# Kernel tail: signalling of the last chunk's scatter-adds, regrouping of the final layernorm tiles, and an early Sqrt on the scalar engine

A Trainium2 kernel in raw Bass, reviewed for correctness before it was run.

## The reference

~~~python
import numpy as np
import jax
import jax.numpy as jnp
def _softmax(x, axis=-1):
    return jax.nn.softmax(x, axis=axis)
def _gelu(x):
    return jax.nn.gelu(x, approximate=True)
def _silu(x):
    return jax.nn.silu(x)
def _sigmoid(x):
    return jax.nn.sigmoid(x)
def _layernorm(x, axis=-1, eps=1e-05):
    m = jnp.mean(x, axis=axis, keepdims=True)
    v = jnp.var(x, axis=axis, keepdims=True)
    return (x - m) / jnp.sqrt(v + eps)
def _scatter_add(tgt, idx, src, axis=0):
    return tgt.at[idx].add(src)
def _segment_sum(src, seg, n):
    return jax.ops.segment_sum(src, seg, n)
kernel_name = 'mk_gnn_ffn_d1_gnn_r8_03ea4a'
def setup_inputs(seed: int=0):
    np.random.seed(seed)
    _w = jnp.asarray
    def _rec_inputs():
        import jax
        import jax.numpy as jnp
        _gk = jax.random.key(seed)
        x = -0.0003019 + 1 * jax.random.normal(jax.random.fold_in(_gk, 1), (1250, 1024), jnp.float32)
        src = jax.random.randint(jax.random.fold_in(_gk, 2), (20000,), 0, 1250, jnp.int32)
        dst = jax.random.randint(jax.random.fold_in(_gk, 3), (20000,), 0, 1250, jnp.int32)
        _o = jnp.argsort(dst, stable=True)
        src = src[_o]
        dst = dst[_o]
        return (x, src, dst)
    x, src, dst = _rec_inputs()
    def _L0_gnn_setup():
        import jax, jax.numpy as jnp
        import numpy as np
        N = 2500
        E = 40000
        D_IN = 1024
        D_OUT = 1024
        key = jax.random.key(seed)
        k1, k2, k3, k4 = jax.random.split(key, 4)
        x = jax.random.normal(k1, (N, D_IN), dtype=jnp.float32)
        edge_index = jax.random.randint(k2, (2, E), 0, N, dtype=jnp.int64)
        W = jax.random.normal(k3, (D_OUT, D_IN), dtype=jnp.float32) * (1.0 / np.sqrt(D_IN))
        b = jax.random.normal(k4, (D_OUT,), dtype=jnp.float32) * 0.01
        return {'x': x, 'edge_index': edge_index, 'W': W, 'b': b}
    _L0_gnn_all = _L0_gnn_setup()
    _L0_gnn_in = {k: v for k, v in _L0_gnn_all.items() if k in ('W', 'b')}
    del _L0_gnn_all
    def _L0_ffn_setup():
        import jax, jax.numpy as jnp
        import numpy as np
        B, S, H = (8, 1024, 1024)
        FF = 512
        E = 8
        TOP_K = 2
        LN_EPS = 1e-12
        def _layernorm(x, w, b):
            mu = jnp.mean(x, axis=-1, keepdims=True)
            var = jnp.mean(jnp.square(x - mu), axis=-1, keepdims=True)
            return (x - mu) * jax.lax.rsqrt(var + LN_EPS) * w + b
        key = jax.random.key(seed)
        ks = jax.random.split(key, 8)
        sc_h = 1.0 / np.sqrt(H)
        sc_ff = 1.0 / np.sqrt(FF)
        return {'hidden_states': jax.random.normal(ks[0], (B, S, H), jnp.float32), 'router_w': jax.random.normal(ks[1], (E, H), jnp.float32) * sc_h, 'router_b': jnp.zeros((E,), jnp.float32), 'w1': jax.random.normal(ks[2], (E, FF, H), jnp.float32) * sc_h, 'b1': jax.random.normal(ks[3], (E, FF), jnp.float32) * 0.01, 'w2': jax.random.normal(ks[4], (E, H, FF), jnp.float32) * sc_ff, 'b2': jax.random.normal(ks[5], (E, H), jnp.float32) * 0.01, 'ln_w': jnp.ones((H,), jnp.float32), 'ln_b': jnp.zeros((H,), jnp.float32)}
    _L0_ffn_all = _L0_ffn_setup()
    _L0_ffn_in = {k: v for k, v in _L0_ffn_all.items() if k in ('router_w', 'router_b', 'w1', 'b1', 'w2', 'b2', 'ln_w', 'ln_b')}
    del _L0_ffn_all
    return {'x': x, 'src': src, 'dst': dst, 'L0_gnn_W': _L0_gnn_in['W'], 'L0_gnn_b': _L0_gnn_in['b'], 'L0_ffn_router_w': _L0_ffn_in['router_w'], 'L0_ffn_router_b': _L0_ffn_in['router_b'], 'L0_ffn_w1': _L0_ffn_in['w1'], 'L0_ffn_b1': _L0_ffn_in['b1'], 'L0_ffn_w2': _L0_ffn_in['w2'], 'L0_ffn_b2': _L0_ffn_in['b2'], 'L0_ffn_ln_w': _L0_ffn_in['ln_w'], 'L0_ffn_ln_b': _L0_ffn_in['ln_b']}
def reference(x, src, dst, L0_gnn_W, L0_gnn_b, L0_ffn_router_w, L0_ffn_router_b, L0_ffn_w1, L0_ffn_b1, L0_ffn_w2, L0_ffn_b2, L0_ffn_ln_w, L0_ffn_ln_b):
    import jax
    import jax.numpy as jnp
    def _L0_gnn_ref(x, edge_index, W, b):
        import jax, jax.numpy as jnp
        import numpy as np
        N = 2500
        E = 40000
        D_IN = 1024
        D_OUT = 1024
        num_nodes = x.shape[0]
        self_idx = jnp.arange(num_nodes, dtype=edge_index.dtype)
        ei = jnp.concatenate([edge_index, jnp.stack([self_idx, self_idx], axis=0)], axis=1)
        row, col = (ei[0], ei[1])
        h = jnp.einsum('nd,od->no', x, W) + b
        deg = jnp.zeros((num_nodes,), dtype=h.dtype).at[row].add(1.0)
        deg_inv_sqrt = deg ** (-0.5)
        norm = deg_inv_sqrt[row] * deg_inv_sqrt[col]
        msg = norm[:, None] * h[col]
        out = jax.ops.segment_sum(msg, row, num_segments=num_nodes)
        return out
    def _L0_ffn_ref(hidden_states, router_w, router_b, w1, b1, w2, b2, ln_w, ln_b):
        import jax, jax.numpy as jnp
        import numpy as np
        B, S, H = (8, 1024, 1024)
        FF = 512
        E = 8
        TOP_K = 2
        LN_EPS = 1e-12
        def _layernorm(x, w, b):
            mu = jnp.mean(x, axis=-1, keepdims=True)
            var = jnp.mean(jnp.square(x - mu), axis=-1, keepdims=True)
            return (x - mu) * jax.lax.rsqrt(var + LN_EPS) * w + b
        b, s, h = hidden_states.shape
        flat = hidden_states.reshape(-1, h)
        logits = flat @ router_w.T + router_b
        topk_vals, topk_idx = jax.lax.top_k(logits, TOP_K)
        topk_w = jax.nn.softmax(topk_vals, axis=-1)
        out = jnp.zeros_like(flat)
        n_exp = w1.shape[0]
        for e in range(n_exp):
            cw = jnp.sum(jnp.where(topk_idx == e, topk_w, 0.0), axis=-1)
            y = jax.nn.gelu(flat @ w1[e].T + b1[e], approximate=False)
            y = y @ w2[e].T + b2[e]
            out = out + y * cw[:, None]
        out = out.reshape(b, s, h) + hidden_states
        return _layernorm(out, ln_w, ln_b)
    edge_index = jnp.stack([src, dst])
    x = x + _L0_gnn_ref(_layernorm(x, axis=-1), edge_index, L0_gnn_W, L0_gnn_b)
    x = x + _L0_ffn_ref(_layernorm(x, axis=-1)[None], L0_ffn_router_w, L0_ffn_router_b, L0_ffn_w1, L0_ffn_b1, L0_ffn_w2, L0_ffn_b2, L0_ffn_ln_w, L0_ffn_ln_b)[0]
    return x
_drawn_inputs = setup_inputs
def setup_inputs(seed=0):
    import zlib
    import numpy as np
    out = dict(_drawn_inputs(seed))
    spreads = {'L0_ffn_router_b': (0.0, 0.1), 'L0_ffn_ln_w': (1.0, 0.2), 'L0_ffn_ln_b': (0.0, 0.1)}
    factors = {'L0_gnn_b': 2.852, 'L0_ffn_b1': 24.252, 'L0_ffn_b2': 8.0}
    for name, (base, spread) in spreads.items():
        noise = np.random.default_rng([zlib.crc32(name.encode()), seed]).standard_normal(out[name].shape)
        drawn = base * np.exp(spread * noise) if base else spread * noise
        out[name] = jnp.asarray(drawn.astype(out[name].dtype))
    for name, factor in factors.items():
        out[name] = (out[name] * factor).astype(out[name].dtype)
    return out
~~~

## The kernel before

This version passed the check below.

Parts that the change does not touch are left out, as marked.

~~~python
from contextlib import ExitStack
import concourse.bass as bass
from concourse import mybir
from concourse.alu_op_type import AluOpType as ALU
F32 = mybir.dt.float32
F16 = mybir.dt.float16
F8 = mybir.dt.float8e4
I32 = mybir.dt.int32
U32 = mybir.dt.uint32
ACT = mybir.ActivationFunctionType
AXX = mybir.AxisListType.X
ds = bass.ds
P = 128
N = 1250
NT = -(-N // P)
NP = NT * P
D = 1024
DK = D // P
HALF = 512
E = 20000
EP = P
ET = -(-E // EP)
BIG = 1000.0
NE = 8
FF = 512
FK = FF // P
PIECES = 8
STAGES = 4
NW = 4 * NT
WD = P // 4
WK = NT * WD
MAIN = 5
RING = 16
EXTRA = 2
ETP = ET + MAIN + EXTRA
NSTEP = -(-(ET - MAIN) // EXTRA)
SPLIT = 4096
WORD = 20
NWORD = NW // WORD
OHW = P + WK
COUNT_GROUPS = (0, 1, 2, 3), (4, 5, 6, 7), (8, 9)
NG = len(COUNT_GROUPS)
PART_1, PART_2 = (0, 1), (2,)
STEP_BLOCKS = (0, 1), (2, 3), (4,), (5,), (6,), (7,), (8,), (9,)
NORM_GROUPS = (0,), (1,), (2, 3, 4, 5), (6, 7, 8, 9)
QUARTERS = 4
AGAIN = 4
WSCALE = 256.0
EPS1 = 1e-5
EPS2 = 1e-12
CT = 3
CH = CT * P
CPE = -(-N // CH)
CAP = CPE * CH
NROW = NP + CH
MAXC = NE + 2 * N // CH + 2
EXACT16 = 2048
RANGE_CONSTS, PE_CONSTS, EDGE_CONSTS, ALL_CONSTS = 4, 7, 8, 15
LAST_GROUPS = (0, 1, 2, 3), (4, 5, 6, 7), (8, 9)
ACT_TILES = (0, 1), (4, 5), (8,)
ADDED = LAST_GROUPS[0]
WHOLE = LAST_GROUPS[1] + LAST_GROUPS[2]
BASE = 336
CPT = CAP // P
BIG_STEPS = (EXACT16 // EP - 1 - MAIN) // EXTRA + 1
assert NWORD * WORD == NW and (MAIN + (BIG_STEPS - 1) * EXTRA) * EP < EXACT16
assert CPE & (CPE - 1) == 0
FIRST = 0, 1
FIRST_CH = len(FIRST) * P
FIRST_TILES = 7
PLAN = 32
EARLY = 4
W2AT = DK * FF
WB = 2 * PIECES * D
LO = PIECES * D
class Steps:
    def __init__(self, eng, sem):
        self.eng, self.sem, self.base, self.k = eng, sem, 0, 0
    def enter(self, base):
        self.base, self.k = base, 0
    def did(self, ins):
        self.k += 1
        ins.then_inc(self.sem, 1)
# ... lines 84 to 88 left out
def build(nc, x, src, dst, dst_rows, wst, b, router_w, router_b, b1, b2, ln_w, ln_b,
          x2_rows, cw_rows, acc_rows, slot_table, out):
    ctx = ExitStack()
    with ctx:
        def sb(name, shape, dt):
            return ctx.enter_context(nc.sbuf_tensor(name, shape, dt))
        def sem(name):
            return ctx.enter_context(nc.semaphore(name))
# ... lines 97 to 250 left out
        b2_row = [wbuf1[:, 2 * PIECES * D + i * 2 * D:2 * PIECES * D + (i + 1) * 2 * D].bitcast(F32) for i in range(2)]
        fin = [wbuf0[:, r * 2 * D:(r + 1) * 2 * D].bitcast(F32) if r < PIECES
               else stage[:, (r - PIECES) * D:(r - PIECES + 1) * D] for r in range(NT)]
        stats5 = oh_all[:, 0:NT * 12].rearrange("p (r s) -> p r s", s=12)
        mv5 = cw2[:, 0:2 * NT].rearrange("p (r s) -> p r s", s=2)
        sum5, minus5, square5 = [cw[:, i * NT:(i + 1) * NT] for i in range(3)]
        var5, std5, rstd5, q5 = [cw2[:, (2 + i) * NT:(3 + i) * NT] for i in range(4)]
        e_hi = [w[:, 0:PIECES * D] for w in (wbuf0, wbuf1)]
        e_lo = [w[:, PIECES * D:2 * PIECES * D] for w in (wbuf0, wbuf1)]
# ... lines 260 to 262 left out
        XT_AT = 2 * (NT - 2) * D
# ... lines 264 to 269 left out
        ps = ctx.enter_context(nc.psum_tensor("ps", [P, 8 * HALF], F32))
# ... lines 271 to 309 left out
        dis_done = sem("dis_done")
        down_done = sem("down_done")
        down_read = sem("down_read")
        dst_rows_in = sem("dst_rows_in")
        dve_step = sem("dve_step")
        dve_step3 = sem("dve_step3")
        dve_step4 = sem("dve_step4")
        dve_step5 = sem("dve_step5")
        e_lo_done = sem("e_lo_done")
        edges_in = sem("edges_in")
        finished = sem("finished")
        first_done = sem("first_done")
        first_hi_done = sem("first_hi_done")
        first_lo_done = sem("first_lo_done")
        gap_done = sem("gap_done")
        gap_exp = sem("gap_exp")
        gelu_done = sem("gelu_done")
        hs_hi_done = sem("hs_hi_done")
        hs_lo_done = sem("hs_lo_done")
        ids_in = sem("ids_in")
        last_adds = sem("last_adds")
        lin_done = sem("lin_done")
        lin_read = sem("lin_read")
        lnb_in = sem("lnb_in")
        mask_done = sem("mask_done")
        needs_done = sem("needs_done")
        onehot_done = sem("onehot_done")
        onehot_used = sem("onehot_used")
        out_added = sem("out_added")
        out_no_done = sem("out_no_done")
        out_stored = sem("out_stored")
        plans_done = sem("plans_done")
        pool_step4 = sem("pool_step4")
        raw_done = sem("raw_done")
        raw_read = sem("raw_read")
        ranges2_done = sem("ranges2_done")
        ranges_done = sem("ranges_done")
        rank_done = sem("rank_done")
        router_done = sem("router_done")
        rows_added = sem("rows_added")
        rstd5_done = sem("rstd5_done")
        rw_hi_done = sem("rw_hi_done")
        rw_lo_done = sem("rw_lo_done")
        scaled = sem("scaled")
        scattered = sem("scattered")
        scattered_first = sem("scattered_first")
# ... lines 356 to 371 left out
        w_scaled = sem("w_scaled")
        weighed = sem("weighed")
        x0_in = sem("x0_in")
        x1_in = sem("x1_in")
        x1b_done = sem("x1b_done")
        x2_first_stored = sem("x2_first_stored")
        x2_stored = sem("x2_stored")
# ... lines 379 to 397 left out
        gathered = [sem(f"gathered{i}") for i in range(CT)]
        added = [sem(f"added{i}") for i in range(CT)]
        extra_done = sem("extra_done")
        extra_used = sem("extra_used")
# ... lines 402 to 404 left out
        def settle(eng):
            eng.sem_inc(carrier, 1)
        def stored(eng, r):
            eng.wait_ge(x2_first_stored, 16 * min(r, FIRST_TILES))
# ... lines 409 to 419 left out
        def _(pool):
# ... lines 421 to 466 left out
            def add_lnb(r):
                rs = slice(r * D, (r + 1) * D)
                pool.wait_ge(xn_done, NT + r + 1)
                g.tensor_tensor(t[:, rs], t[:, rs], b_row[:], ALU.add).then_inc(x1b_done, 1)
            def gather_first(i, ids, tiles):
                g.indirect_dma_start(out=gx0[i], out_offset=None, in_=x2_rows[0:CH + tiles * P, :],
                                     in_offset=bass.IndirectOffsetOnAxis(ap=ids[:, i:i + 1].bitcast(U32), axis=0)
                                     ).then_inc(gathered[i], 16)
            pool.wait_ge(lnb_in, 16)
            pool.wait_ge(consts_in, 16 * 5)
            for r in range(NT + 2):
                if r < NT - 1:
                    xs_lo(NT + r)
                if 2 <= r:
# ... lines 481 to 487 left out
                    for n in range(2):
                        c = 2 * (r - 2) + n
                        g.indirect_dma_start(out=slot_table, out_offset=bass.IndirectOffsetOnAxis(
                            ap=slots[:, c:c + 1].bitcast(U32), axis=0), in_=token_no[:, r - 2:r - 1],
                            in_offset=None).then_inc(scattered_first if r - 2 < FIRST_TILES else scattered, 16)
                if 2 <= r < NT:
                    split_lo(PIECES + r - 2, e_hi[0], e_lo[0])
# ... lines 495 to 519 left out
            def chunk(c, ahead=None, last=False):
                if isinstance(c, int):
# ... lines 522 to 529 left out
                    chunk_ids(0, ids_out)
                else:
                    st4.enter(3 * c if last else 3 * c + 1)
                    for i in range(CT):
                        pool.wait_ge(added[i], 16 * c)
                    pool.sem_inc(rows_added, 1)
                    if last:
                        pool.sem_inc(last_adds, 1)
                    chunk_ids(c, ids_out)
                if ahead is not None:
                    for i in range(CT):
                        pool.wait_ge(gathered[i], 16 * c + 32)
                    pool.wait_ge(x4_done, DK * c + DK)
                    settle(pool)
                    chunk_ids(c + 2, ids)
                    gather(ahead)
                for i in range(CT):
                    pool.wait_ge(y_ready, CT * c + (i + 1))
                    settle(pool)
                    g.indirect_dma_start(out=acc_rows, out_offset=bass.IndirectOffsetOnAxis(
                        ap=ids_out[:, i:i + 1].bitcast(U32), axis=0), in_=y_out[i], in_offset=None,
                        compute_op=ALU.add).then_inc(added[i], 16)
                    if last and i:
                        pool.wait_ge(added[i - 1], 16 * c + 16)
                        pool.sem_inc(last_adds, 1)
                if not last:
                    pool.wait_ge(cw_copied, c + 1)
                    settle(pool)
                    chunk_ids(c + 1, ids_weights)
                    gather_weights(ids_weights)
                else:
                    pool.wait_ge(added[CT - 1], 16 * c + 16)
                    pool.sem_inc(last_adds, 1)
            last_1 = pool.value_load(lasts_i[0:1, 1:2], min_val=NE - 2, max_val=MAXC - 4)
            last_2 = pool.value_load(lasts_i[0:1, 2:3], min_val=NE - 3, max_val=MAXC - 5)
            chunk(0, gx0)
            with pool.Fori(0, last_2 // 2) as pair:
                chunk(pair * 2 + 1, gx)
                chunk(pair * 2 + 2, gx0)
            with pool.If(last_2 % 2):
                chunk(last_2, gx)
            chunk(last_1)
            chunk(c_last, last=True)
            g.iota(out_no, [[P, NT]], base=0, channel_multiplier=1).then_inc(out_no_done, 1)
            pool.wait_ge(out_no_done, 1)
            pool.wait_ge(out_stored, 16 * len(ADDED))
            for r in ADDED:
                pool.wait_ge(scaled, r + 1)
                g.indirect_dma_start(out=out, out_offset=bass.IndirectOffsetOnAxis(
                    ap=out_no[:, r:r + 1].bitcast(U32), axis=0), in_=fin[r], in_offset=None,
                    compute_op=ALU.add).then_inc(out_added, 16)
            pool.wait_ge(out_added, 16 * len(ADDED))
        @block.sync
        def _(sp):
# ... lines 584 to 623 left out
            for r in range(NT):
# ... lines 625 to 627 left out
                sp.wait_ge(xs_done, NT + r + 1)
                sp.dma_start(x2_rows[rows, :], xs.bitcast(F32)).then_inc(x2_first_stored if r < FIRST_TILES else x2_stored, 16)
                if r == FIRST_TILES + 1:
                    sp.wait_ge(scattered_first, 16 * 2 * FIRST_TILES)
                    sp.dma_start(ids_first[:], slot_table_v[:, 0, 0:len(FIRST)]).then_inc(ids_in, 16)
                if 2 <= r:
                    piece(PIECES + STAGES + r - 2, True)
            sp.wait_ge(cw_done, 1)
            sp.dma_start(cw_rows[CH:, :].rearrange("(r p) e -> p r e", p=P),
                         cw[:].rearrange("p (r e) -> p r e", e=NE)).then_inc(cw_stored, 16)
            sp.wait_ge(scattered, 16 * 2 * (NT - FIRST_TILES))
            sp.dma_start(ids[:], slot_table_v[:, 0, 0:CT]).then_inc(ids_in, 16)
            sp.dma_start(slot_ids_v, slot_table_v).then_inc(table_loaded, 16)
            pieces = wst.rearrange("i q p d -> (i q) p d")
            with sp.Fori(PIECES // STAGES * 2 + 1, (NE + 1) * PIECES // STAGES) as u:
                for s in range(STAGES):
                    sp.wait_ge(e_lo_done, u * STAGES + (s - STAGES + 1 - 2 * PIECES))
                    sp.dma_start(stage[:, s * D:(s + 1) * D], pieces[ds(u * STAGES + s, 1)].rearrange("o p d -> (o p) d")
                                 ).then_inc(stage_in[s], 16)
            sp.wait_ge(x1b_done, NT)
            for r in ADDED:
                sp.dma_start(out[r * P:(r + 1) * P, :], t[:, r * D:(r + 1) * D]).then_inc(out_stored, 16)
            sp.wait_ge(e_lo_done, (NE - 1) * PIECES)
            sp.wait_ge(needs_done, 1)
            for r in range(NT):
                sp.wait_ge(last_adds, sp.value_load(needs[0:1, r:r + 1], min_val=1, max_val=CT + 1))
                settle(sp)
                sp.dma_start(fin[r], acc_rows[CH + r * P:CH + (r + 1) * P, :]).then_inc(fin_in[r], 16)
            for n, r in enumerate(WHOLE):
                sp.wait_ge(finished, n + 1)
                sp.dma_start(out[r * P:(r + 1) * P, :], fin[r]).then_inc(out_stored, 16)
            sp.wait_ge(out_stored, 16 * NT)
        @block.scalar
        def _(act):
            a = nc.scalar
            scaled_of = Steps(act, w_scaled)
            def split_hi(q, hi):
                s, j = q % STAGES, q % PIECES
                piece = stage[:, s * D:(s + 1) * D]
                act.wait_ge(stage_in[s], (q // STAGES) * 16 + 16)
                scaled_of.link(a.activation(piece, piece, ACT.Copy, scale=WSCALE))
                a.activation(hi[:, j * D:(j + 1) * D], piece, ACT.Copy).then_inc(w_hi_done, 1)
            def sqrt_var(r):
                act.wait_ge(var_done, len(NORM_GROUPS) + r + 1)
                a.activation(std[:, 1:2], std[:, 0:1], ACT.Sqrt).then_inc(std_done, 1)
            def weight_hi(q):
                act.wait_ge(stage_in[q % STAGES], (q // STAGES) * 16 + 16)
                a.activation(w_hi[:, q * D:(q + 1) * D], stage[:, q % STAGES * D:(q % STAGES + 1) * D], ACT.Copy,
                             scale=WSCALE).then_inc(w_hi_done, 1)
            def norm_std(n):
                cs = slice(NORM_GROUPS[n][0], NORM_GROUPS[n][-1] + 1)
                act.wait_ge(var_done, n + 1)
                a.activation(std5[:, cs], var5[:, cs], ACT.Sqrt).then_inc(std_done, 1)
            def xs_hi(m):
                act.wait_ge(xn_done, m + 1)
                if m:
                    act.wait_ge(xt_done, m)
                a.activation(xs[:, 0:D], xn, ACT.Copy).then_inc(xs_hi_done, 1)
            def raw_out(w):
                m, j = w // 4, w % 4
# ... lines 688 to 691 left out
                with act.If(big):
                    if m >= 2:
                        act.wait_ge(raw_lo_done, m - 1)
                    a.activation(raw32, strip, ACT.Copy).then_inc(raw32_done, 1)
                a.activation(hi, strip, ACT.Copy).then_inc(raw_read, 1)
            def count_hi(m, groups):
                for g in groups:
                    his = COUNT_GROUPS[g]
                    q, at = NG * m + g, m * NP + his[0] * P
                    act.wait_ge(count_done, q + 1)
                    a.activation(ct_hi[:, at:at + len(his) * P], count_ps[q % 2][:, 0:len(his) * P], ACT.Copy
                                 ).then_inc(count_hi_read, 1)
            def xt_hi(m):
                act.wait_ge(xt_done, m + 1)
                a.activation(xt[:, m % 2 * 2 * D:m % 2 * 2 * D + D], xt_ps, ACT.Copy).then_inc(xt_hi_done, 1)
            def h_out(m, lin_ps=lin_ps):
                act.wait_ge(lin_done, m + 1)
                a.activation(t[:, m * D:(m + 1) * D], lin_ps, ACT.Copy, scale=1.0 / WSCALE).then_inc(lin_read, 1)
            act.wait_ge(consts_done, RANGE_CONSTS + 1)
            a.activation(hold[:, 1:2], span[:, 7:8], ACT.Sqrt)
            act.wait_ge(b_in, 16)
            a.activation(bias2[0:1, :], bias_row, ACT.Copy, scale=WSCALE).then_inc(bias_hi_done, 1)
            weight_hi(0)
            norm_std(0)
# ... lines 716 to 761 left out
            act.wait_ge(deg_summed, 1)
            a.activation(deg_s[:], deg_f[:], ACT.Sqrt).then_inc(deg_sqrt, 1)
            act.wait_ge(spare_in, 1 + 16 * 3 * CT)
            act.wait_ge(dis_done, 1)
            def hs_hi(m):
                a.activation(hs[:, ds(m * 2 * D, D)], t[:, ds(m * D, D)], ACT.Copy,
                             scale=dis[:, ds(m, 1)]).then_inc(hs_hi_done, 1)
            act.wait_ge(lin_read, NT - 1)
            for m in range(NT - 1):
# ... lines 771 to 774 left out
            act.wait_ge(consts_in, 16 * 5)
            a.activation(rw_hi[:], rw[:], ACT.Copy, scale=WSCALE).then_inc(rw_hi_done, 1)
            for r in range(NT + 1):
                if r >= 1:
                    act.wait_ge(x2t_done, r)
                    act.wait_ge(router_done, r - 1)
                    a.activation(x2t[:, 0:D], x2t_ps, ACT.Copy).then_inc(x2t_hi_done, 1)
                if r < NT:
                    sqrt_var(r)
                    act.wait_ge(xn_done, NT + r + 1)
                    act.wait_ge(x2t_done, r)
                    stored(act, r)
                    a.activation(xs[:, 0:D], xn, ACT.Copy).then_inc(xs_hi_done, 1)
                if 2 <= r < NT:
                    split_hi(PIECES + r - 2, e_hi[0])
# ... lines 790 to 799 left out
            act.dma_start(b2_row[0], b2[0:1, :].rearrange("o d -> (o d)").partition_broadcast(P)).then_inc(b2_in[0], 16)
            act.sem_inc(gelu_done, FK)
            def turned(c, j, at=0):
                act.wait_ge(x4_done, c * DK + (j + 1))
                a.activation(x4[:, j * 2 * CH + at:(2 * j + 1) * CH], x4_ps[j % 2][:, at:], ACT.Copy
                             ).then_inc(x4_hi_done, 1)
            def piece_hi(e, j, split):
                s = j % STAGES
                act.wait_ge(stage_in[s], (e + 2) * (16 * PIECES // STAGES) + 16 * (j // STAGES + 1))
                a.activation(split[:, j * D:(j + 1) * D], stage[:, s * D:(s + 1) * D], ACT.Copy,
                             scale=WSCALE).then_inc(w_hi_done, 1)
            for j in range(2, DK):
                first_turned(j)
# ... lines 813 to 817 left out
            for j in range(DK):
                turned(0, j, FIRST_CH)
            def chunk(c, e, split, first=False, last=False):
                if split is not None and not first:
                    for j in range(EARLY):
                        piece_hi(e, j, split)
                for f in range(FK):
                    act.wait_ge(up_done, c * FK + (f + 1))
                    settle(act)
                    a.activation(y32[:, f * CH:(f + 1) * CH], up_ps[f], ACT.Gelu, bias=b1t[:, ds(e * FK + f, 1)],
                                 scale=1.0 / WSCALE).then_inc(gelu_done, 1)
                if last:
                    return
                for j in range(DK):
                    turned(c + 1, j)
                    if split is not None and 2 <= j < 2 + PIECES - EARLY:
                        piece_hi(e, EARLY + j - 2, split)
            def next_bias(e, h, c0):
# ... lines 836 to 838 left out
            def expert(e, h, split):
                plan = act.value_load(plans[0:1, ds(e, 1)], min_val=0, max_val=PLAN ** 2 * 4 - 1)
                c0, c1 = plan // (4 * PLAN), plan // 4 % PLAN
                act.wait_ge(down_done, c0 * (2 * CT) + 1)
                if isinstance(e, int) and e == NE - 1:
                    settle(act)
                    c_last = act.value_load(last_chunk[:], min_val=NE - 1, max_val=MAXC - 3)
                    with act.If(c_last > c0):
                        with act.Fori(c0, c_last) as c:
                            chunk(c, e, None)
                    chunk(c_last, e, None, last=True)
                else:
                    next_bias(e, h, c0)
                    chunk(c0, e, split)
# ... lines 853 to 858 left out
                with act.Fori(1, end_first) as c:
                    chunk(c, 0, None)
            act.wait_ge(plans_done, 1)
            expert(1, 1, e_hi[0])
            with act.Fori(1, NE // 2 - 1) as pair:
                for h in range(2):
                    expert(pair * 2 + h, h, e_hi[1 - h])
            expert(NE - 2, 0, e_hi[1])
            expert(NE - 1, 1, None)
            st5 = Steps(act, act_step5)
            junk = [gx[i][:, 0:D] for i in range(2)]
            def sums_of(n):
                for r in ACT_TILES[n]:
                    act.wait_ge(fin_in[r], 16)
                    st5.link(a.activation(junk[0], fin[r], ACT.Copy, accum_out=sum5[:, r:r + 1]))
                    st5.link(a.activation(minus5[:, r:r + 1], sum5[:, r:r + 1], ACT.Copy, scale=-1.0 / D))
                    st5.did(a.activation(junk[1], fin[r], ACT.Square, bias=minus5[:, r:r + 1],
                                         accum_out=square5[:, r:r + 1]))
                st5.wait()
                cs = slice(ACT_TILES[n][0], ACT_TILES[n][-1] + 1)
                a.activation(square5[:, cs], square5[:, cs], ACT.Copy, scale=1.0 / D).then_inc(square5_done, 1)
            sums_of(0)
            for n, tiles in enumerate(LAST_GROUPS):
                cs = slice(tiles[0], tiles[-1] + 1)
                act.wait_ge(var5_done, n + 1)
                a.activation(std5[:, cs], var5[:, cs], ACT.Sqrt).then_inc(std5_done, 1)
                if n + 1 < len(ACT_TILES):
                    sums_of(n + 1)
                if tiles[0] not in ADDED:
                    continue
                act.wait_ge(rstd5_done, n + 1)
                for r in tiles:
                    act.wait_ge(weighed, r + 1)
                    a.activation(fin[r], fin[r], ACT.Copy, scale=rstd5[:, r:r + 1]).then_inc(scaled, 1)
        @block.vector
        def _(dve):
            v = nc.vector
            step = Steps(dve, dve_step)
            def newton(r, x, q, steps):
                steps.link(v.tensor_tensor(q, r, x, ALU.mult))
                steps.link(v.tensor_tensor(q, q, r, ALU.mult))
                steps.link(v.tensor_scalar(q, q, -0.5, 1.5, ALU.mult, ALU.add))
                return v.tensor_tensor(r, r, q, ALU.mult)
            def newton_col(r, x, q, steps):
                steps.link(v.tensor_scalar(q, r, x, r, ALU.mult, ALU.mult))
                steps.link(v.tensor_scalar(q, q, -0.5, 1.5, ALU.mult, ALU.add))
                return v.tensor_scalar(r, r, q, None, ALU.mult)
            def carry_wait(col):
                v.tensor_copy(hold[:, 0:1], col)
            def layernorm_stats(xm, eps, steps):
                steps.did(v.bn_stats(stats[:, 0:6], xm[0]))
                steps.did(v.bn_stats(stats[:, 6:12], xm[1]))
                steps.wait()
                carry_wait(stats[:, 0:1])
                steps.link(v.bn_aggr(mv[:], stats[:]))
# ... lines 914 to 924 left out
            def norm_rstd(n):
                cs = slice(NORM_GROUPS[n][0], NORM_GROUPS[n][-1] + 1)
                dve.wait_ge(std_done, n + 1)
                step.link(v.reciprocal(rstd5[:, cs], std5[:, cs]))
                step.link(newton(rstd5[:, cs], var5[:, cs], q5[:, cs], step))
            def xn_of(m):
                v.tensor_scalar(xn, t[:, m * D:(m + 1) * D], mv5[:, m, 0:1], rstd5[:, m:m + 1],
                                ALU.subtract, ALU.mult).then_inc(xn_done, 1)
            def xs_lo(m):
# ... lines 934 to 1263 left out
            def add_lnb(r):
                rs = ds(r * D, D)
                v.tensor_tensor(t[:, rs], t[:, rs], b_row[:], ALU.add).then_inc(x1b_done, 1)
            def piece_lo(e, j, split):
                hi, lo = split
# ... lines 1269 to 1287 left out
            v.tensor_copy(plans[:], plans_f[:]).then_inc(plans_done, 1)
            def chunk(c, e, h, split, first=False, last=False):
                st4.enter(c * LINKS4)
                if split is not None and not first:
# ... lines 1292 to 1305 left out
                for i in range(CT):
                    for n in range(2):
# ... lines 1308 to 1319 left out
                        if split is not None and 1 <= k <= PIECES - EARLY:
                            piece_lo(e, EARLY + k - 1, split)
                if last:
                    return
                dve.wait_ge(y_ready, c * CT + CT)
                v.tensor_copy(hold[:, 1:2], hold[:, 0:1]).then_inc(y_ready_b2, 1)
                if split is not None and not first:
                    add_lnb(e)
                    for r, at in ((0, 1), (NT - 3, NE - 2)):
                        if isinstance(e, int) and e == at:
                            add_lnb(r)
            LINKS4 = FK
            def expert(e, h, pair, split):
                plan = dve.value_load(plans[0:1, ds(e, 1)], min_val=0, max_val=PLAN ** 2 * 4 - 1)
                c0, c1 = plan // (4 * PLAN), plan // 4 % PLAN
                dve.wait_ge(b2_in[h], pair * 16 + 16)
                if isinstance(e, int) and e == NE - 1:
                    settle(dve)
                    c_last = dve.value_load(last_chunk[:], min_val=NE - 1, max_val=MAXC - 3)
                    with dve.If(c_last > c0):
                        with dve.Fori(c0, c_last) as c:
                            chunk(c, e, h, None)
                    chunk(c_last, e, h, None, last=True)
                else:
                    chunk(c0, e, h, split)
                    with dve.If(c1 > c0 + 1):
# ... lines 1346 to 1367 left out
            def weigh(r):
                by_act = any(r in pair for pair in ACT_TILES)
                mean, centre = (minus5[:, r:r + 1], ALU.add) if by_act else (mv5[:, r, 0:1], ALU.subtract)
                v.scalar_tensor_tensor(fin[r], fin[r], mean, lnw_row[:], centre, ALU.mult).then_inc(weighed, 1)
            for n, tiles in enumerate(LAST_GROUPS):
                own = tiles
                if n < len(ACT_TILES):
                    own = tiles[len(ACT_TILES[n]):]
                cs = slice(own[0], own[-1] + 1)
                for r in own:
                    dve.wait_ge(fin_in[r], 16)
                    st5.did(v.bn_stats(stats5[:, r, 0:6], fin[r][:, 0:HALF]))
                    st5.did(v.bn_stats(stats5[:, r, 6:12], fin[r][:, HALF:D]))
                st5.wait()
                for r in own:
                    st5.did(v.bn_aggr(mv5[:, r, :], stats5[:, r, :]))
                st5.wait()
                ins = v.tensor_scalar(var5[:, cs], mv5[:, cs, 1], EPS2, None, ALU.add)
                if n < len(ACT_TILES):
                    st5.did(ins)
                    cs = slice(tiles[0], own[0])
                    dve.wait_ge(square5_done, n + 1)
                    ins = v.tensor_scalar(var5[:, cs], square5[:, cs], EPS2, None, ALU.add)
                    st5.wait()
                ins.then_inc(var5_done, 1)
                cs = slice(tiles[0], tiles[-1] + 1)
                for r in tiles[:-1]:
                    weigh(r)
                dve.wait_ge(std5_done, n + 1)
                dve.wait_ge(var5_done, n + 1)
                st5.link(v.reciprocal(rstd5[:, cs], std5[:, cs]))
                newton(rstd5[:, cs], var5[:, cs], q5[:, cs], st5).then_inc(rstd5_done, 1)
                weigh(tiles[-1])
                if tiles[0] in WHOLE:
                    dve.wait_ge(x1b_done, NT)
                    dve.wait_ge(rstd5_done, n + 1)
                    for r in tiles:
                        dve.wait_ge(weighed, r + 1)
                        v.scalar_tensor_tensor(fin[r], fin[r], rstd5[:, r:r + 1], t[:, r * D:(r + 1) * D],
                                               ALU.mult, ALU.add).then_inc(finished, 1)
        @block.tensor
        def _(pe):
            mm = nc.tensor.matmul
            pe.wait_ge(consts_done, PE_CONSTS)
            pe.wait_ge(spans_cols, 1)
            for i, vv in enumerate((first_v, last_v)):
                for h in range(2):
                    ins = nc.tensor.transpose(misc_ps[:, (2 * i + h) * P:(2 * i + h + 1) * P], vv[:, h, :], ident[:])
            ins.then_inc(spans_tr, 1)
            pe.wait_ge(spans_n, 1)
            mm(misc_ps[0:1, 0:NW], span[0:NW, 5:6], tri[0:NW, :], start=True, stop=True)
            mm(misc_ps[0:1, NW:2 * NW], span[0:NW, 5:6], ident[0:NW, 0:NW], start=True, stop=True)
            mm(misc_ps[0:1, 2 * NW:3 * NW], span[0:NW, 3:4], ident[0:NW, 0:NW], start=True,
               stop=True).then_inc(spans_ps, 1)
            def transposed(out, rows):
                for j in range(DK):
                    for h in range(2):
                        ins = mm(out[:, j * P:(j + 1) * P], rows[:, h * D + j * P:h * D + (j + 1) * P], ident16[:],
# ... lines 1426 to 1476 left out
            def linear(m, quarter, out=lin_ps):
                if quarter == 0:
                    pe.wait_ge(xt_lo_done, m + 1)
                    if m and out is lin_ps:
                        pe.wait_ge(lin_read, m)
                per = 2 * DK // QUARTERS
# ... lines 1483 to 1585 left out
            def rank(r):
# ... lines 1587 to 1597 left out
                ins.then_inc(rank_done, 1)
            def turn_first(j, tiles):
                for i in tiles:
                    if j == 0:
# ... lines 1602 to 1650 left out
            def up_rest(c, w):
                pe.wait_ge(x4_lo_done, c * DK + (DK + 2))
                def step(j):
                    for f in range(FK):
# ... lines 1655 to 1659 left out
                        mm(o, wbufs[:, ws], x_lo, start=False, stop=False, skip_group_check=True)
                        mm(o, wbufs[:, ws_lo], x_hi, start=False, stop=not first, skip_group_check=True)
                step(0)
                with pe.Fori(1, DK) as j:
                    step(j)
            def down(c, w, last=False):
                if not last:
                    turn4(c + 1, 0)
                    turn4(c + 1, 1)
                for i in range(CT):
                    for n in range(2):
# ... lines 1671 to 1680 left out
                        ins.then_inc(down_done, 1)
                        if not last:
                            turn4(c + 1, k + 2)
            def half_of(c):
# ... lines 1685 to 1701 left out
            pe.wait_ge(slots_done, NT)
            for j in range(2):
                turn_first(j, range(len(FIRST), CT)).then_inc(x4_done, 1)
            up(0, 0, first=FIRST_CH)
            pe.wait_ge(chunks_done, 1)
            pe.wait_ge(plans_done, 1)
            c_last = pe.value_load(last_chunk[:], min_val=NE - 1, max_val=MAXC - 3)
            with pe.Fori(0, c_last) as c:
                weights_ready(chunk_downs, c)
                down(c, half_of(c))
                e = pe.value_load(chunk_at[0:1, ds(c + 1, 1)], min_val=0, max_val=NE * CPE - 1) // CPE
                w = e % 2 * WB
                plan = pe.value_load(plans[0:1, ds(e, 1)], min_val=0, max_val=PLAN ** 2 * 4 - 1)
                pe.wait_ge(gelu_done, c * FK + 2 * FK)
                settle(pe)
                weights_ready(chunk_ups, c + 1)
                with pe.If(plan % 4):
                    up_rest(c + 1, w)
                up(c + 1, w, BASE)
            weights_ready(chunk_downs, c_last)
            down(c_last, half_of(c_last), True)
def kernel(x, src, dst, L0_gnn_W, L0_gnn_b, L0_ffn_router_w, L0_ffn_router_b, L0_ffn_w1, L0_ffn_b1, L0_ffn_w2,
           L0_ffn_b2, L0_ffn_ln_w, L0_ffn_ln_b):
    import numpy as np
    import concourse.bacc as bacc
    from concourse.bass_utils import run_bass_kernel_spmd
    x = np.asarray(x)
    xp = np.zeros((NP, D), np.float32)
    xp[:N] = x
    src, dst = np.asarray(src), np.asarray(dst)
    def edge_tiles(a, behind):
        rows = np.full((ET * EP,), behind, a.dtype)
        rows[:E] = a
        return rows.reshape(ET, EP)
    wst = np.zeros((NE + 1, PIECES, P, D), np.float32)
    wst[0] = np.asarray(L0_gnn_W).T.reshape(PIECES, P, D)
    w1 = np.asarray(L0_ffn_w1).transpose(0, 2, 1).reshape(NE, DK // 2, 2, P, FF)
    wst[1:, :DK // 2] = w1.transpose(0, 1, 3, 2, 4).reshape(NE, DK // 2, P, D)
    wst[1:, DK // 2:] = np.asarray(L0_ffn_w2).transpose(0, 2, 1).reshape(NE, FK, P, D)
    arrays = {
        "x": xp,
        "src": np.ascontiguousarray(edge_tiles(src, -1).T),
        "dst": np.ascontiguousarray(edge_tiles(dst, -1).T),
# ... lines 1745 to 1756 left out
    args = {k: nc.dram_tensor(k + "_in", a.shape, mybir.dt.from_np(a.dtype), kind="ExternalInput").ap()
            for k, a in arrays.items()}
    y = nc.dram_tensor("out_dram", (NP, D), F32, kind="ExternalOutput").ap()
    scratch = {
        "x2_rows": nc.dram_tensor("x2_rows", (NROW, D), F32).ap(),
        "cw_rows": nc.dram_tensor("cw_rows", (NROW, NE), F32).ap(),
        "acc_rows": nc.dram_tensor("acc_rows", (NROW, D), F32).ap(),
        "slot_table": nc.dram_tensor("slot_table", (NE * CAP, 1), I32).ap(),
# ... lines 1765 to 1769 left out
~~~

## The change

The tail should start sooner after the last expert chunk. Pool no longer stops between the three final scatter-adds to report each one. Each add gets its own semaphore in `last_added`, and SP and PE, idle by then, turn those completions into counts on `last_adds`. The ten output tiles are regrouped as 3, 4 and 3 to match the order in which their rows become final, with ACT taking two tiles of statistics per group. A dummy Sqrt after the last Gelu brings in the Sqrt table before the real one is needed.

~~~diff
--- before.py
+++ after.py
@@ -55,12 +55,12 @@
 NROW = NP + CH
 MAXC = NE + 2 * N // CH + 2
 EXACT16 = 2048
 RANGE_CONSTS, PE_CONSTS, EDGE_CONSTS, ALL_CONSTS = 4, 7, 8, 15
-LAST_GROUPS = (0, 1, 2, 3), (4, 5, 6, 7), (8, 9)
-ACT_TILES = (0, 1), (4, 5), (8,)
-ADDED = LAST_GROUPS[0]
-WHOLE = LAST_GROUPS[1] + LAST_GROUPS[2]
+LAST_GROUPS = (0, 1, 2), (3, 4, 5, 6), (7, 8, 9)
+ACT_TILES = (0, 1), (3, 4), (7, 8)
+ADDED = LAST_GROUPS[0] + LAST_GROUPS[1][:1]
+WHOLE = LAST_GROUPS[1][1:] + LAST_GROUPS[2]
 BASE = 336
 CPT = CAP // P
 BIG_STEPS = (EXACT16 // EP - 1 - MAIN) // EXTRA + 1
 assert NWORD * WORD == NW and (MAIN + (BIG_STEPS - 1) * EXTRA) * EP < EXACT16
@@ -327,8 +327,9 @@
         hs_hi_done = sem("hs_hi_done")
         hs_lo_done = sem("hs_lo_done")
         ids_in = sem("ids_in")
         last_adds = sem("last_adds")
+        last_added = [sem(f"last_added{i}") for i in range(CT)]
         lin_done = sem("lin_done")
         lin_read = sem("lin_read")
         lnb_in = sem("lnb_in")
         mask_done = sem("mask_done")
@@ -547,20 +548,14 @@
                     pool.wait_ge(y_ready, CT * c + (i + 1))
                     settle(pool)
                     g.indirect_dma_start(out=acc_rows, out_offset=bass.IndirectOffsetOnAxis(
                         ap=ids_out[:, i:i + 1].bitcast(U32), axis=0), in_=y_out[i], in_offset=None,
-                        compute_op=ALU.add).then_inc(added[i], 16)
-                    if last and i:
-                        pool.wait_ge(added[i - 1], 16 * c + 16)
-                        pool.sem_inc(last_adds, 1)
+                        compute_op=ALU.add).then_inc(last_added[i] if last else added[i], 16)
                 if not last:
                     pool.wait_ge(cw_copied, c + 1)
                     settle(pool)
                     chunk_ids(c + 1, ids_weights)
                     gather_weights(ids_weights)
-                else:
-                    pool.wait_ge(added[CT - 1], 16 * c + 16)
-                    pool.sem_inc(last_adds, 1)
             last_1 = pool.value_load(lasts_i[0:1, 1:2], min_val=NE - 2, max_val=MAXC - 4)
             last_2 = pool.value_load(lasts_i[0:1, 2:3], min_val=NE - 3, max_val=MAXC - 5)
             chunk(0, gx0)
             with pool.Fori(0, last_2 // 2) as pair:
@@ -648,8 +643,10 @@
             for r in ADDED:
                 sp.dma_start(out[r * P:(r + 1) * P, :], t[:, r * D:(r + 1) * D]).then_inc(out_stored, 16)
             sp.wait_ge(e_lo_done, (NE - 1) * PIECES)
             sp.wait_ge(needs_done, 1)
+            sp.wait_ge(last_added[0], 16)
+            sp.sem_inc(last_adds, 1)
             for r in range(NT):
                 sp.wait_ge(last_adds, sp.value_load(needs[0:1, r:r + 1], min_val=1, max_val=CT + 1))
                 settle(sp)
                 sp.dma_start(fin[r], acc_rows[CH + r * P:CH + (r + 1) * P, :]).then_inc(fin_in[r], 16)
@@ -876,21 +873,21 @@
                                          accum_out=square5[:, r:r + 1]))
                 st5.wait()
                 cs = slice(ACT_TILES[n][0], ACT_TILES[n][-1] + 1)
                 a.activation(square5[:, cs], square5[:, cs], ACT.Copy, scale=1.0 / D).then_inc(square5_done, 1)
+            a.activation(hold[:, 1:2], hold[:, 0:1], ACT.Sqrt)
             sums_of(0)
             for n, tiles in enumerate(LAST_GROUPS):
                 cs = slice(tiles[0], tiles[-1] + 1)
                 act.wait_ge(var5_done, n + 1)
                 a.activation(std5[:, cs], var5[:, cs], ACT.Sqrt).then_inc(std5_done, 1)
                 if n + 1 < len(ACT_TILES):
                     sums_of(n + 1)
-                if tiles[0] not in ADDED:
-                    continue
-                act.wait_ge(rstd5_done, n + 1)
                 for r in tiles:
-                    act.wait_ge(weighed, r + 1)
-                    a.activation(fin[r], fin[r], ACT.Copy, scale=rstd5[:, r:r + 1]).then_inc(scaled, 1)
+                    if r in ADDED:
+                        act.wait_ge(rstd5_done, n + 1)
+                        act.wait_ge(weighed, r + 1)
+                        a.activation(fin[r], fin[r], ACT.Copy, scale=rstd5[:, r:r + 1]).then_inc(scaled, 1)
         @block.vector
         def _(dve):
             v = nc.vector
             step = Steps(dve, dve_step)
@@ -1397,12 +1394,12 @@
                 dve.wait_ge(var5_done, n + 1)
                 st5.link(v.reciprocal(rstd5[:, cs], std5[:, cs]))
                 newton(rstd5[:, cs], var5[:, cs], q5[:, cs], st5).then_inc(rstd5_done, 1)
                 weigh(tiles[-1])
-                if tiles[0] in WHOLE:
-                    dve.wait_ge(x1b_done, NT)
-                    dve.wait_ge(rstd5_done, n + 1)
-                    for r in tiles:
+                for r in tiles:
+                    if r in WHOLE:
+                        dve.wait_ge(x1b_done, NT)
+                        dve.wait_ge(rstd5_done, n + 1)
                         dve.wait_ge(weighed, r + 1)
                         v.scalar_tensor_tensor(fin[r], fin[r], rstd5[:, r:r + 1], t[:, r * D:(r + 1) * D],
                                                ALU.mult, ALU.add).then_inc(finished, 1)
         @block.tensor
@@ -1719,8 +1716,11 @@
                     up_rest(c + 1, w)
                 up(c + 1, w, BASE)
             weights_ready(chunk_downs, c_last)
             down(c_last, half_of(c_last), True)
+            for i in range(1, CT):
+                pe.wait_ge(last_added[i], 16)
+                pe.sem_inc(last_adds, 1)
 def kernel(x, src, dst, L0_gnn_W, L0_gnn_b, L0_ffn_router_w, L0_ffn_router_b, L0_ffn_w1, L0_ffn_b1, L0_ffn_w2,
            L0_ffn_b2, L0_ffn_ln_w, L0_ffn_ln_b):
     import numpy as np
     import concourse.bacc as bacc
~~~

## The check

The check is the build for the chip, then a run in the instruction-level simulator with its race detector on. The run must end, and the outputs must be finite and agree with the reference within bounds. The ways it can end:

A. it passes
B. a data race: two accesses to the same memory (SBUF, PSUM or DRAM) that nothing orders, a PSUM bank conflict among them
C. a semaphore race: a wait that different increments can meet, or an increment or clear that is not ordered with a wait and can change what the wait sees
D. deadlock or hang: instructions wait on each other for ever, whether the build finds the cycle, the simulator stops, or the run times out
E. NaN or inf turns up in an output or on the way
F. wrong values: finite, but they differ from the reference by more than the check allows
G. a read of memory that was never written or still holds another tile's data, or an access out of bounds
H. the build refuses the kernel: no space, an operand or instruction that the hardware rules do not allow, or a check of the builder such as low-precision accumulation
I. the chip stops the program with an error

## The review, before the run

**Counts on `last_adds`.** The old version had four increments, all from Pool. Now Pool gives one after `pool.wait_ge(added[i], 16 * c)`. SP gives one after `sp.wait_ge(last_added[0], 16)`, and PE gives two after `last_added[1]` and `last_added[2]`. The total is still CT+1 = 4, the largest value in `needs`.

SP's and PE's increments are not ordered with each other. SP, however, waits only after its own increment. Pool's increment precedes the issue of add 0, so it precedes SP's too. Values 1 and 2 are therefore already reached in SP's past. Value 3 needs PE's first increment and value 4 needs its second. The meaning holds. A strict checker could still object that PE's first increment can land before SP's.

**`added` and `last_added`.** The last chunk no longer bumps `added`, and no visible wait needs it to. Each `last_added[i]` receives one DMA's 16, so no two DMAs share a count. This follows the one-semaphore-per-in-flight-DMA advice in the Trainium skill, "DMA: Bandwidth & Descriptors".

**Deadlock.** Before SP blocks on `last_added[0]`, it has issued every weight piece and the ADDED stores. PE's new waits come after its last `down`. No cycle found.

**Groups.**
- ADDED is 0–3 and WHOLE is 4–9.
- `weighed` rises in order 0..9: DVE weighs 0,1,2, then 3,4,5,6, then 7,8,9.
- ACT scales 0–2 at n=0 and tile 3 at n=1, after `rstd5_done` ≥ 2 and `weighed` ≥ 4. `scaled` reaches 4.
- `finished` counts 4,5,6,7,8,9, which matches `enumerate(WHOLE)`.
- DVE's `own` is (2), (5,6), (9), and the ACT slices 0:2, 3:5, 7:9 are contiguous.
- `by_act` follows ACT_TILES, so `minus5` and `mv5` are chosen correctly.

**Weight buffers under `fin`.** Tiles 0–7 land in `wbuf0`, last used by expert 6. Add 0 of the last chunk comes after all earlier adds, so these loads stay ordered.

**`out_no`.** The iota now runs while the last adds may be in flight. This is safe if `out_no` does not share bytes with `ids_out` or `y_out`; their definitions are not shown.

**The new Sqrt: least trusted.** `a.activation(hold[:, 1:2], hold[:, 0:1], ACT.Sqrt)` has no wait of its own. DVE writes the same column in every chunk but the last: `v.tensor_copy(hold[:, 1:2], hold[:, 0:1]).then_inc(y_ready_b2, 1)`. The write to order against is the one of chunk c_last−1.

Before the Sqrt, ACT waits only on `up_done` for c_last in `chunk(c_last, e, None, last=True)`. PE's `up(c_last)` depends on DVE's low halves of `x4`, apparently made inside the i/n loop of chunk c_last−1. It also depends on weight pieces, finished by k = 4 of expert 6's first chunk. Both precede the `hold` copy in DVE's program, so they do not cover it.

`y_ready_b2` looks like the guard for reloading `b2_row` in `next_bias`. That is last called for expert 6, so it can cover only chunks before that expert's first. DVE's first later signals are `x1b_done` and its work on chunk c_last's Gelu output, and ACT waits on neither before the Sqrt.

The first wait in `sums_of(0)`, on `fin_in`, would order the two: it descends through `last_added[0]` from a DVE result of chunk c_last. The Sqrt stands before it. In time the two writes are probably microseconds apart and the bytes are scratch, so values would not change. A detector that follows ordering edges would report write against write on `hold[:, 1:2]`.

The older Sqrt into this column ran at kernel start, long before DVE used it.

**Numerics and space.** The arithmetic of each path is the same; tiles 3 and 7 move to ACT's statistics and tile 5 to DVE's. Three more semaphores should fit.

A 0.30, B 0.44, C 0.14, D 0.02, E 0.01, F 0.03, G 0.02, H 0.03, I 0.01

Forecast: B.

## The result

The version failed with a data race.

~~~text
RaceCondition: Single-core race (core 0)
WRITE(hold) without proper synchronization with prior op WRITE(hold) which is DVE instruction #1217, but this WRITE is only synchronized with DVE instructions through #1216.
Prior Instruction I-9802 : DVE TensorCopy wait:S[y_ready]>=R[DVE_tmp_9799] out=[dt.float32@hold_set+1:[[2, 128], [1, 1]]] in=[dt.float32@hold_set:[[2, 128], [1, 1]]]  update:S[y_ready_b2]++1
Current Instruction I-3460 : ACT Activation out=[dt.float32@hold_set+1:[[2, 128], [1, 1]]] in=[dt.float32@hold_set:[[2, 128], [1, 1]], 0, 1, 0] func=ActivationFunctionType.Sqrt 
~~~

## The repair

A later version passed the same check. Against the failing version:

~~~diff
--- before.py
+++ after.py
@@ -868,19 +868,19 @@
                 for r in ACT_TILES[n]:
                     act.wait_ge(fin_in[r], 16)
                     st5.link(a.activation(junk[0], fin[r], ACT.Copy, accum_out=sum5[:, r:r + 1]))
                     st5.link(a.activation(minus5[:, r:r + 1], sum5[:, r:r + 1], ACT.Copy, scale=-1.0 / D))
                     st5.did(a.activation(junk[1], fin[r], ACT.Square, bias=minus5[:, r:r + 1],
                                          accum_out=square5[:, r:r + 1]))
                 st5.wait()
                 cs = slice(ACT_TILES[n][0], ACT_TILES[n][-1] + 1)
                 a.activation(square5[:, cs], square5[:, cs], ACT.Copy, scale=1.0 / D).then_inc(square5_done, 1)
-            a.activation(hold[:, 1:2], hold[:, 0:1], ACT.Sqrt)
+            a.activation(minus5[:, NT - 1:NT], ident[:, 0:1], ACT.Sqrt)
             sums_of(0)
             for n, tiles in enumerate(LAST_GROUPS):
                 cs = slice(tiles[0], tiles[-1] + 1)
                 act.wait_ge(var5_done, n + 1)
                 a.activation(std5[:, cs], var5[:, cs], ACT.Sqrt).then_inc(std5_done, 1)
                 if n + 1 < len(ACT_TILES):
                     sums_of(n + 1)
                 for r in tiles:
                     if r in ADDED:
~~~

## Why

**The lines.** Two instructions on different engines write the second column of `hold`. ACT has the added line `a.activation(hold[:, 1:2], hold[:, 0:1], ACT.Sqrt)`, placed before `sums_of(0)`. DVE has `v.tensor_copy(hold[:, 1:2], hold[:, 0:1]).then_inc(y_ready_b2, 1)` in its `chunk`, after `if last: return`, so every chunk but the last runs it. The tool prints the same output for both: `hold_set+1:[[2, 128], [1, 1]]`, column 1 of a two-column tensor on 128 partitions.

**The order of events.** The added Sqrt carries no wait, so it inherits only what ACT waited for earlier. Just before it ACT runs the last expert's last chunk, where each Gelu follows `act.wait_ge(up_done, c * FK + (f + 1))`. That chunk then returns.

PE's `up` for the last chunk appears to need only DVE work that comes before the copy of the preceding chunk (some of these lines are left out), and nothing shown makes PE wait for the copy itself. The copy's own signal is `y_ready_b2`, and no shown ACT line waits on it before the Sqrt.

The report matches this: ACT is "only synchronized with DVE instructions through #1216", and the copy is #1217, one instruction further. The copy's wait on `y_ready` uses a register value, which fits the run-time `c` in `dve.wait_ge(y_ready, c * CT + CT)`.

The next ACT wait, `act.wait_ge(fin_in[r], 16)` in `sums_of(0)`, would have ordered the two. `fin_in` follows SP's load, which follows `last_added[0]`, which follows Pool's wait on `y_ready` for the last chunk. DVE comes to that chunk after the copy. The Sqrt stands ahead of this wait.

**The repair.** One line changes: the Sqrt now reads `ident[:, 0:1]` and writes `minus5[:, NT - 1:NT]`. That column belongs to tile 9. `ACT_TILES` in this version is (0, 1), (3, 4), (7, 8), so `sums_of` never writes the column. `weigh(9)` takes its mean from `mv5`, so nothing shown reads it as `minus5`. `ident` serves PE as an identity matrix, and the uses of it shown are reads.

The conflicting pair of writes no longer exists, so this is a cure rather than a silenced check. The early Sqrt stays where it was. `minus5` lies in `cw`, whose earlier use, stored to `cw_rows`, had to be ordered before this write; the passing run, with the race detector on, reported no race there.

**Lines with no part in it.** `last_added`, the `last_adds` increments on SP and PE, the new groups and the reshaped `ADDED`/`WHOLE` loops are unchanged in the version that passed.

**Not settled.** The message does not name the chunk of the copy; c_last − 1 is the reading the code supports best. It does not say what #1216 is. The waiter on `y_ready_b2` is in lines left out.

## On a chip

Harm on a chip is unlikely: no shown line reads `hold[:, 1:2]`, and the `y_ready_b2` increment does not depend on the value copied, so whichever write lands last changes no result. This rests on the code shown and was not run; "Trainium Architecture — The Big Picture" in the Trainium skill does call unsynchronised access to the same memory a real hazard, so a later reader of that column would make it one.

## The review in hindsight

The review was right in both letter and place. The deciding step was to list the other writer of the added line's destination and then walk ACT's waits backwards: "`a.activation(hold[:, 1:2], hold[:, 0:1], ACT.Sqrt)` has no wait of its own." It then reasoned, in part about lines left out, that the DVE work behind `up_done` comes before the copy in DVE's program. The tool's #1216 against #1217 agrees: ACT's ordering stops one instruction short of the copy.

It also found that the first wait after the Sqrt, on `fin_in`, would have ordered the pair. It said as well that values would not change, and did not let that turn the forecast into a pass.

The 0.14 on a semaphore race was more than the `last_adds` hand-off deserved. The review had itself shown that SP waits only after its own increment and that Pool's comes earlier still. The later version passed with those lines untouched.

## What to carry to other kernels

When an instruction is added only for a side effect, such as bringing in an activation table early, check its dummy operands like any others: find every engine that writes or reads the destination, every engine that writes the source, and the wait that orders each. Moving work ahead of a wait also gives up the ordering which that wait carried. A scratch column that another engine still writes is not free; look for bytes that nothing else still writes or reads, and check that their earlier uses are ordered before the new write. The detector objects to the unordered pair even when no shown line reads the value.
